# A change to a kernel

A Trainium2 kernel in raw Bass. Each change is traced through the code before it is run; then its result is given, and at the end why.

## The inputs

The reference program's inputs, by name, type and shape:

~~~text
x: float32 [64, 128, 512]
fside_16xSxS_0: float32 [16, 128, 128]
cond_64: float32 [64, 64]
mask_BxS_bk0: bool [64, 128]
mask_BxS_bf1: bool [64, 128]
L0_cond_g_in: float32 [512]
L0_cond_null_attn_bias: float32 [16]
L0_cond_Wq: float32 [512, 1024]
L0_cond_Wkv: float32 [512, 128]
L0_cond_Wo: float32 [1024, 512]
L0_cond_g_out: float32 [512]
L1_cond_g_norm: float32 [512]
L1_cond_Wq: float32 [512, 1024]
L1_cond_Wkv: float32 [512, 128]
L1_cond_q_scale: float32 [64]
L1_cond_k_scale: float32 [64]
L1_cond_null_attn_bias: float32 [16]
L1_cond_w0: float32 [1, 512]
L1_cond_b0: float32 [512]
L1_cond_g0: float32 [512]
L1_cond_w1: float32 [512, 512]
L1_cond_b1: float32 [512]
L1_cond_g1: float32 [512]
L1_cond_w2: float32 [512, 16]
L1_cond_b2: float32 [16]
L1_cond_Wout: float32 [1024, 512]
L1_cond_g_out: float32 [512]
~~~

## The kernel

This version passes the check below. Parts that the changes do not touch are left out, as marked.

~~~python
from contextlib import ExitStack
import concourse.bass as bass
from concourse import mybir
F32 = mybir.dt.float32
F32R = mybir.dt.float32r
U8 = mybir.dt.uint8
ALU = mybir.AluOpType
ACT = mybir.ActivationFunctionType
AX = mybir.AxisListType
P = 128
EPS = 1e-5
NEG = -1e38
NORM_FLOOR = 1e-24
# ... lines 14 to 29 stand in the diff
    eng.wait_ge(sem, value)
def wait_apart(eng, sem, value, passed):
    if not isinstance(value, int):
        eng.wait_ge(sem, value)
# ... lines 34 to 58 stand in the diff
            stage(u)
def row(ap, n):
    return ap.unsqueeze(0).to_broadcast([P, n])
def part(stage, *args):
    return lambda u: stage(u, *args)
HALF = 64
WIDTH = (1 + HALF, 1 + 2 * HALF)
AT = (0, 2 * WIDTH[0])
ROW = 2 * (WIDTH[0] + WIDTH[1])
def block(ap, b):
    return ap[..., AT[b]:AT[b] + 2 * WIDTH[b]].rearrange("... (e w) -> ... e w", w=WIDTH[b])
def by_block(ap, b):
    return ap[:, :].rearrange("p (c b i) -> p b c i", b=2, i=HALF)[:, b, :, :]
def build(nc, x, bias0, null_kv, keep0, keep1, L0, L1, out):
    NB, S, D = x.shape
    H = bias0.shape[0]
    INNER = L0["Wq"].shape[1]
    DH = INNER // H
    KC = D // P
    PAIRS = H // 2
    COLS = INNER + 2 * DH
    HG = 6
    QB = [(0, HG * DH), (HG * DH, 2 * HG * DH), (2 * HG * DH, COLS)]
    QH = [(0, HG), (HG, 2 * HG), (2 * HG, H)]
    Q2 = 2 * HG * DH
    KO, VO = INNER - Q2, INNER - Q2 + DH
    NG = 4
    assert S == P and DH == HALF and H == 4 * NG and D == 512
    ctx = ExitStack()
    with ctx:
        def sb(name, shape, dt=F32, where=ctx):
            return where.enter_context(nc.sbuf_tensor(name, shape, dt))
        def sem(name):
            return ctx.enter_context(nc.semaphore(name))
        psum = ctx.enter_context(nc.psum_tensor("psum", [P, 8, 512], F32))
        Q = [psum[:, b, :] for b in range(3)]
        SP = [psum[:, 3 + b, :] for b in range(2)]
# ... lines 96 to 101 left out
        bias = [sb(f"bias{n}", [P, NG, ROW]) for n in range(2)]
        g_out = [sb(f"g_out{n}", [P, D]) for n in range(2)]
        k_scale = [sb(f"k_scale{n}", [P, 1]) for n in range(2)]
        null_v = sb("null_v", [P, DH])
# ... lines 106 to 116 left out
        setup(nc, ctx, null_kv, bias0, L0, L1, first_loads, dict(
            KC=KC, COLS=COLS, INNER=INNER, DH=DH, H=H, D=D, S=S, PAIRS=PAIRS, NG=NG, w_hi=w_hi, w_lo=w_lo, wo_hi=wo_hi, wo_lo=wo_lo,
            bias=bias, g_out=g_out, k_scale=k_scale, null_v=null_v, null_v_col=null_v_col, ident=ident,
            eps_col=eps_col, root_col=root_col, keys=keys, psum=psum))
        x_res = sb("x_res", [P, D])
        x1 = sb("x1", [P, D])
        x1_res = sb("x1_res", [P, D])
        x_out = sb("x_out", [P, D])
# ... lines 125 to 128 left out
        q_t = sb("q_t", [P, NG, 2, P])
        k_dup = sb("k_dup", [P, 2, DH])
        v_diff = [sb(f"v_diff{n}", [P, DH]) for n in range(2)]
        v_pair = [sb(f"v_pair{n}", [P, 2, DH]) for n in range(2)]
        masked_bias = [sb(f"masked_bias{n}", [P, NG, ROW]) for n in range(2)]
        pad_neg = [sb(f"pad_neg{n}", [P, 1 + S]) for n in range(2)]
        probs = sb("probs", [P, NG, ROW])
        weights = sb("weights", [P, NG, 3, P])
        probs_t = sb("probs_t", [P, NG, 3, P])
# ... lines 138 to 150 left out
        neg_max = sb("neg_max", [P, NG, 2, 2])
        den = sb("den", [P, NG, 2, 2])
        den_inv = sb("den_inv", [P, NG, 2, 2])
        x_res_loaded = sem("x_res_loaded")
        x1_copied, out_stored = sem("x1_copied"), sem("out_stored")
        bn_in_done, mv_in_done, ln_in_done, rstd_in_done = (sem(n) for n in ("bn_in_done", "mv_in_done", "ln_in_done", "rstd_in_done"))
        xn_done, xt_done, x_hi_done, x_lo_done = (sem(n) for n in ("xn_done", "xt_done", "x_hi_done", "x_lo_done"))
        proj_done = [sem(f"proj_done{n}") for n in range(3)]
        q_ready = [sem(f"q_ready{n}") for n in range(3)]
        q_squared = [sem(f"q_squared{n}") for n in range(3)]
        norm_summed = [sem(f"norm_summed{n}") for n in range(3)]
        norm_floored = [sem(f"norm_floored{n}") for n in range(3)]
        norm_ln_done = [sem(f"norm_ln_done{n}") for n in range(3)]
        norm_inv_done = [sem(f"norm_inv_done{n}") for n in range(3)]
        v_pair_zeroed, v_pair_ready = sem("v_pair_zeroed"), sem("v_pair_ready")
        v_pair_loaded = [sem(f"v_pair_loaded{n}") for n in range(2)]
        v_ready, k_ready, kt_done, keys_ready = (sem(n) for n in ("v_ready", "k_ready", "kt_done", "keys_ready"))
        qt_done = [sem(f"qt_done{n}") for n in range(2)]
        qt_copied = [sem(f"qt_copied{n}") for n in range(2)]
        pad_started = sem("pad_started")
        pad_neg_done, masked_bias_done = sem("pad_neg_done"), sem("masked_bias_done")
        scores_done = [sem(f"scores_done{n}") for n in range(NG)]
        biased = [sem(f"biased{n}") for n in range(NG)]
        max_done = [sem(f"max_done{n}") for n in range(NG)]
        exp_done = [sem(f"exp_done{n}") for n in range(NG)]
        den_inv_done = [sem(f"den_inv_done{n}") for n in range(NG)]
        probs_done = [sem(f"probs_done{n}") for n in range(NG)]
        pt_done = [sem(f"pt_done{n}") for n in range(NG)]
        pt_copied = [sem(f"pt_copied{n}") for n in range(NG)]
        values_done = [sem(f"values_done{n}") for n in range(2)]
        o_hi_done = [sem(f"o_hi_done{n}") for n in range(2)]
        o_lo_done = [sem(f"o_lo_done{n}") for n in range(2)]
        y_done, bn_out_done, mv_out_done, ln_out_done, rstd_out_done, y_read = (
            sem(n) for n in ("y_done", "bn_out_done", "mv_out_done", "ln_out_done", "rstd_out_done", "y_read"))
        layer_done = [sem(f"layer_done{n}") for n in range(2)]
        sp_passed, dve_passed, pool_passed = sem("sp_passed"), sem("dve_passed"), sem("pool_passed")
        program = ctx.enter_context(nc.Block())
        @program.sync
# ... lines 189 to 224 stand in the diff
            def transpose_x(u):
                wait(pe, xn_done, u.done)
                wait(pe, keys_ready, u.prev)
                for c in range(KC):
                    t = nc.tensor.transpose(Q[2][:, c * P:(c + 1) * P], xn[:, c * P:(c + 1) * P], ident[:, :])
                t.then_inc(xt_done, 1)
            def project(u, banks):
                for b in banks:
                    if b == 2:
                        wait(pe, x_lo_done, u.done)
                    else:
                        wait(pe, qt_copied[b], u.prev)
                    lo, hi = QB[b]
                    n = 0
                    for xs, ws in ((x_hi, w_hi), (x_hi, w_lo), (x_lo, w_hi)):
                        for c in range(KC):
                            m = nc.tensor.matmul(Q[b][:, 0:hi - lo], xs[:, c * P:(c + 1) * P], ws[u.layer][:, c, lo:hi],
                                                 start=(n == 0), stop=(n == 3 * KC - 1))
                            n += 1
                    m.then_inc(proj_done[b], 1)
            def transpose_k(u):
                wait(pe, k_ready, u.done)
                wait(pe, q_ready[2], u.done)
                nc.tensor.transpose(Q[2][:, 0:P], k_dup[:, :, :].rearrange("p a d -> p (a d)"), ident[:, :]).then_inc(kt_done, 1)
            def transpose_q(u):
                for half in range(2):
                    wait(pe, q_ready[2 * half], u.done)
                    wait(pe, q_ready[1], u.done)
                    rows = Q[half].rearrange("p (g b t i) -> p g b t i", g=2, b=2, t=2)
                    for j in range(4):
                        q = (4 * half + j) * P
                        tr = nc.tensor.transpose(rows[:, j // 2, :, j % 2, :], q_sb[:, q:q + P], ident[:, :])
                    tr.then_inc(qt_done[half], 1)
            def scores(u, groups):
                for g in groups:
                    if g == 0:
                        wait(pe, keys_ready, u.done)
                    wait(pe, qt_copied[g // 2], u.done)
                    if g < 2:
                        wait(pe, pt_copied[g + 2], u.prev)
                    else:
                        wait(pe, biased[g - 2], u.done)
                    for b in range(2):
                        m = nc.tensor.matmul(block(SP[g % 2], b), q_t[:, g, b, :],
                                             keys[u.layer][:, :, 0:WIDTH[b]], start=True, stop=True)
                    m.then_inc(scores_done[g], 1)
            def transpose_p(u, groups):
                for g in groups:
                    wait(pe, probs_done[g], u.done)
                    wait(pe, biased[g + 2] if g < 2 else pt_copied[g - 2], u.done)
                    for k in range(3):
                        t = nc.tensor.transpose(SP[g % 2][:, k * P:(k + 1) * P], weights[:, g, k, :], ident[:, :])
                    t.then_inc(pt_done[g], 1)
            def values(u):
                for b in (1, 0):
                    if b == 1:
                        wait(pe, v_ready, u.done)
                        for g in range(NG):
# ... lines 283 to 292 stand in the diff
            def project_out(u, p):
                if p == 0:
                    for b in range(2):
                        wait(pe, o_hi_done[b], u.done)
                    wait(pe, y_read, u.prev)
                if p == 2:
                    for b in range(2):
                        wait(pe, o_lo_done[b], u.done)
                os, ws = ((o_hi, wo_hi), (o_hi, wo_lo), (o_lo, wo_hi))[p]
                for j in range(PAIRS):
                    m = nc.tensor.matmul(Y[:, 0:D], os[:, j * P:(j + 1) * P], ws[u.layer][:, j, :],
                                         start=(p == 0 and j == 0), stop=(p == 2 and j == PAIRS - 1))
                if p == 2:
                    m.then_inc(y_done, 1)
            def opening(u, v, w):
                run_stages((part(scores, (0, 1)), u), (part(project_out, 0), v), (transpose_x, w),
# ... lines 309 to 324 stand in the diff
                wait(act, ready, u.done)
                nc.scalar.activation(tmp, var, ACT.Ln, bias=eps_col[:, 0:1]).then_inc(between, 1)
                wait(act, between, u.done)
                nc.scalar.activation(res, tmp, ACT.Exp, scale=-0.5).then_inc(finished, 1)
            def rstd_of_input(u):
                root(mv_in[:, 1:2], ln_in[:, :], rstd_in[:, :], mv_in_done, ln_in_done, rstd_in_done, u)
            def rstd_of_output(u):
                root(mv_out[:, 1:2], ln_out[:, :], rstd_out[:, :], mv_out_done, ln_out_done, rstd_out_done, u)
            def split_x(u):
                wait(act, xt_done, u.done)
                nc.scalar.copy(x_hi[:, :], Q[2][:, :]).then_inc(x_hi_done, 1)
            def take_q(u, b):
                if u.layer == 1:
                    return
                lo, hi = QH[b]
                wait(act, proj_done[b], u.done)
                nc.scalar.copy(q_sb[:, lo * DH:hi * DH], Q[b][:, 0:(hi - lo) * DH]).then_inc(q_ready[b], 1)
            def square(u, b):
                if u.layer == 0:
                    return
                lo, hi = QH[b]
                wait(act, proj_done[b], u.done)
                if b == 2:
                    nc.scalar.activation(k_dup[:, 0, :], Q[2][:, KO:KO + DH], ACT.Square, accum_out=norm_sq[:, H:H + 1])
                nc.scalar.activation(q_sb[:, lo * DH:hi * DH], Q[b][:, 0:(hi - lo) * DH], ACT.Square).then_inc(q_squared[b], 1)
            def inverse_root(u, b):
                if u.layer == 0:
                    return
                lo, hi = QH[b]
                hi += (b == 2)
                wait(act, norm_floored[b], u.sdone)
                nc.scalar.activation(norm_ln[:, lo:hi], norm_sq[:, lo:hi], ACT.Ln, scale=NORM_SCALE).then_inc(norm_ln_done[b], 1)
                wait(act, norm_ln_done[b], u.sdone)
                nc.scalar.activation(norm_inv[:, lo:hi], norm_ln[:, lo:hi], ACT.Exp, scale=-0.5,
                                     bias=root_col[:, 0:1]).then_inc(norm_inv_done[b], 1)
            def take_qt(u):
                for half in range(2):
                    wait(act, qt_done[half], u.done)
                    nc.scalar.copy(q_t[:, 2 * half:2 * half + 2, :, :],
                                   Q[half].rearrange("p (g b m) -> p g b m", g=2, b=2)).then_inc(qt_copied[half], 1)
            def exponential(u, groups):
                for g in groups:
                    wait(act, max_done[g], u.done)
                    for b in (1, 0):
                        for e in range(2):
                            s = block(probs[:, g, :], b)[:, e, :]
                            x_ = nc.scalar.activation(s, s, ACT.Exp, bias=neg_max[:, g, b, e:e + 1], accum_out=den[:, g, b, e:e + 1])
                    x_.then_inc(exp_done[g], 1)
            def take_pt(u, groups):
                for g in groups:
                    wait(act, pt_done[g], u.done)
                    nc.scalar.copy(probs_t[:, g, :, :], SP[g % 2][:, 0:3 * P].rearrange("p (k i) -> p k i", k=3)).then_inc(pt_copied[g], 1)
            def split_o(u):
                for b in (1, 0):
# ... lines 379 to 395 stand in the diff
                if u.layer == 0:
                    wait(dve, xa_loaded, u.sdone * 16)
                else:
                    wait(dve, layer_done[0], u.sdone)
                nc.vector.bn_stats(bn_in[:, :], (xa, x1)[u.layer][:, :]).then_inc(bn_in_done, 1)
                wait_apart(dve, bn_in_done, u.done, dve_passed)
                nc.vector.bn_aggr(mv_in[:, :], bn_in[:, :]).then_inc(mv_in_done, 1)
            def normalise(u):
                wait(dve, rstd_in_done, u.done)
                wait(dve, xt_done, u.prev)
                nc.vector.tensor_scalar(xn[:, :], (xa, x1)[u.layer][:, :], mv_in[:, 0:1], rstd_in[:, 0:1], ALU.subtract,
                                        ALU.mult).then_inc(xn_done, 1)
            def split_x(u):
                wait(dve, x_hi_done, u.done)
                nc.vector.tensor_tensor(x_lo[:, :], Q[2][:, :], x_hi[:, :].bitcast(F32), ALU.subtract).then_inc(x_lo_done, 1)
            def take_kv(u):
                kv = Q[2]
                if u.layer == 0:
# ... lines 414 to 421 stand in the diff
                    nc.vector.tensor_copy(q_sb[:, Q2:INNER], kv[:, 0:INNER - Q2]).then_inc(q_ready[2], 1)
            def norms(u, b):
                if u.layer == 0:
                    return
                lo, hi = QH[b]
                wait(dve, q_squared[b], u.sdone)
                nc.vector.tensor_reduce(norm_sq[:, lo:hi], q_sb[:, lo * DH:hi * DH].rearrange("p (h d) -> p h d", d=DH),
                                        AX.X, ALU.add).then_inc(norm_summed[b], 1)
                wait(dve, norm_summed[b], u.sdone)
                hi += (b == 2)
                nc.vector.tensor_scalar(norm_sq[:, lo:hi], norm_sq[:, lo:hi], NORM_FLOOR, None, ALU.max).then_inc(norm_floored[b], 1)
            def unit_q(u, b):
                if u.layer == 0:
                    return
                lo, hi = QH[b]
                wait(dve, norm_inv_done[b], u.sdone)
                if b == 2:
                    nc.vector.tensor_scalar(k_dup[:, :, :], Q[2][:, KO:KO + DH].unsqueeze(1).to_broadcast([P, 2, DH]),
                                            norm_inv[:, H:H + 1], None, ALU.mult).then_inc(k_ready, 1)
                nc.vector.tensor_tensor(q_sb[:, lo * DH:hi * DH].rearrange("p (h d) -> p h d", d=DH),
                                        Q[b][:, 0:(hi - lo) * DH].rearrange("p (h d) -> p h d", d=DH),
                                        norm_inv[:, lo:hi].unsqueeze(2).to_broadcast([P, hi - lo, DH]),
                                        ALU.mult).then_inc(q_ready[b], 1)
            def take_kt(u):
                wait(dve, kt_done, u.done)
                for e in range(2):
                    half = slice(e * DH, (e + 1) * DH)
                    t = nc.vector.tensor_scalar(keys[u.layer][half, e, 1:1 + S], Q[2][half, 0:S], k_scale[u.layer][half, 0:1], None, ALU.mult)
                t.then_inc(keys_ready, 1)
            def add_bias(u, groups):
                for g in groups:
                    if g == 0:
                        wait(dve, masked_bias_done, u.done)
                    wait(dve, scores_done[g], u.done)
                    nc.vector.tensor_tensor(probs[:, g, :], SP[g % 2][:, 0:ROW], masked_bias[u.layer][:, g, :], ALU.add).then_inc(biased[g], 1)
            def row_max(u, groups):
                for g in groups:
                    wait(dve, biased[g], u.done)
                    for b in range(2):
                        m = nc.vector.tensor_reduce(neg_max[:, g, b, :], block(probs[:, g, :], b), AX.X, ALU.max, negate=True)
                    m.then_inc(max_done[g], 1)
            def inverse_sum(u, groups):
                for g in groups:
                    wait(dve, exp_done[g], u.done)
                    nc.vector.reciprocal(den_inv[:, g, :, :], den[:, g, :, :]).then_inc(den_inv_done[g], 1)
            def split_o(u):
                for b in (1, 0):
                    wait(dve, o_hi_done[b], u.done)
                    nc.vector.scalar_tensor_tensor(by_block(o_lo, b), O[b].rearrange("p (c i) -> p c i", i=HALF), null_v_col[:, 0:1],
                                                   by_block(o_hi, b).bitcast(F32), ALU.add, ALU.subtract).then_inc(o_lo_done[b], 1)
            def start_finish(u):
                dst = (x1, x_out)[u.layer]
                wait(dve, y_done, u.done)
                nc.vector.bn_stats(bn_out[:, :], Y[:, 0:D]).then_inc(bn_out_done, 1)
                wait_apart(dve, bn_out_done, u.done, dve_passed)
                nc.vector.bn_aggr(mv_out[:, :], bn_out[:, :]).then_inc(mv_out_done, 1)
                wait(dve, mv_out_done, u.done)
                if u.layer == 0:
                    wait(dve, x1_copied, u.same * 16)
                else:
                    wait(dve, out_stored, u.same * 16)
                nc.vector.scalar_tensor_tensor(dst[:, :], Y[:, 0:D], mv_out[:, 0:1], g_out[u.layer][:, :], ALU.subtract,
                                               ALU.mult).then_inc(y_read, 1)
            def end_finish(u):
                dst, res = (x1, x_res) if u.layer == 0 else (x_out, x1_res)
                wait(dve, rstd_out_done, u.done)
                wait(dve, y_read, u.done)
                wait(dve, x_res_loaded if u.layer == 0 else x1_copied, u.sdone * 16)
                nc.vector.scalar_tensor_tensor(dst[:, :], dst[:, :], rstd_out[:, 0:1], res[:, :], ALU.mult,
                                               ALU.add).then_inc(layer_done[u.layer], 1)
# ... lines 492 to 510 stand in the diff
                nc.gpsimd.memset(pad_neg[n][:, 0:1], 0.0).then_inc(pad_started, 1)
            pool.wait_ge(pad_started, 2)
            def mask_bias(u):
                wait(pool, keep_loaded[u.layer], u.sdone * 16)
                wait_apart(pool, masked_bias_done, u.prev, pool_passed)
                nc.gpsimd.tensor_scalar(pad_neg[u.layer][:, 1:1 + S], keep[u.layer][:, :], -NEG, NEG, ALU.mult, ALU.add).then_inc(pad_neg_done, 1)
                wait(pool, biased[NG - 1], u.before)
                wait(pool, pad_neg_done, u.done)
                for b in (1, 0):
                    for half in range(2):
                        gs = slice(2 * half, 2 * half + 2)
                        m = nc.gpsimd.tensor_tensor(block(masked_bias[u.layer][:, gs, :], b), block(bias[u.layer][:, gs, :], b),
# ... lines 523 to 530 stand in the diff
                        w = weights[:, g, 0:2, :] if b == 1 else weights[:, g, 2, :].rearrange("p (e k) -> p e k", e=2)
# ... lines 532 to 540 stand in the diff
        v[n] for n in ("w_hi", "w_lo", "wo_hi", "wo_lo", "bias", "g_out", "k_scale", "keys"))
    null_v, null_v_col, ident, eps_col, root_col, psum = (
        v[n] for n in ("null_v", "null_v_col", "ident", "eps_col", "root_col", "psum"))
    layers = (L0, L1)
    diagonals = nc.dram_tensor("diagonals", [H, 2 * S], F32, kind="Internal").ap()
    with ExitStack() as scratch:
        def sb(name, shape, dt=F32):
            return scratch.enter_context(nc.sbuf_tensor(name, shape, dt))
        def sem(name):
            return ctx.enter_context(nc.semaphore(name))
        RAW = 7
        raw = sb("raw", [P, RAW, COLS])
        g_in = [sb(f"g_in{n}", [P, KC]) for n in range(2)]
        null_k = sb("null_k", [P, DH])
        null_k_col = sb("null_k_col", [P, 1])
        null_bias = [sb(f"null_bias{n}", [P, H]) for n in range(2)]
        scale_col = sb("scale_col", [P, 2])
        nk_sq = sb("nk_sq", [P, DH])
        nk = sb("nk", [P, 4])
        rows = sb("rows", [P, 5, D])
        h = sb("h", [P, D])
        sig = sb("sig", [P, D])
        h_t = sb("h_t", [P, D])
        w1 = sb("w1", [P, KC, D])
        w2 = sb("w2", [P, KC, H])
        b2 = sb("b2", [P, H])
        bn = sb("bn", [P, 6])
        mv = sb("mv", [P, 2])
        rs = sb("rs", [P, 2])
        pos = sb("pos", [P, 1])
        neg_tile = sb("neg_tile", [H, S])
        flip = sb("flip", [P, P])
        diag_sb = sb("diag_sb", [P, H])
        diag_t = sb("diag_t", [H, S])
        null_loaded, gain_loaded, rest_loaded, rows_loaded, w1_loaded = (
# ... lines 576 to 583 left out
        diag_loaded = [sem(f"diag_loaded{c}") for c in range(NG)]
        halves = [slice(e * DH, (e + 1) * DH) for e in range(2)]
        null_loads = [(null_k[:, :], row(null_kv[0], DH))]
# ... lines 587 to 591 left out
        rest_loads = [(null_v[:, :], row(null_kv[1], DH))]
        rest_loads += [(g_out[n][:, :], row(L["g_out"], D)) for n, L in enumerate(layers)]
        for g in range(NG):
# ... lines 595 to 604 left out
        def split_piece(i):
            kind, n, c = pieces[i]
            slot = raw[:, i % RAW, :]
            if kind == "in":
                return slot, w_hi[n][:, c, :], w_lo[n][:, c, :]
            flat = lambda t: t[n][:, 2 * c:2 * c + 2, :].rearrange("p a d -> p (a d)")
            return slot[:, 0:2 * D], flat(wo_hi), flat(wo_lo)
        def wait_piece(eng, i):
            eng.wait_ge(raw_loaded[i % RAW], 32 * (i // RAW + 1))
        def wait_lo(eng, i):
            eng.wait_ge(lo_done[lo_engine[i]], sum(e == lo_engine[i] for e in lo_engine[:i + 1]))
# ... lines 616 to 622 left out
        def start(eng, loads, loaded):
            for dst, src in loads:
                eng.dma_start(dst, src, allow_slow_non_contiguous=True).then_inc(loaded, 16)
        with nc.Block() as program:
            marks = {}
            @program.vector
            def _(dve):
# ... lines 630 to 636 left out
                def low_part(i):
# ... lines 638 to 642 left out
                    if kind == "in":
                        V.scalar_tensor_tensor(lo, src, g_in[n][:, c:c + 1], hi.bitcast(F32), ALU.mult,
                                               ALU.subtract).then_inc(lo_done["dve"], 1)
                    else:
                        V.tensor_tensor(lo, src, hi.bitcast(F32), ALU.subtract).then_inc(lo_done["dve"], 1)
                def statistics(layer, gain):
                    step(V.bn_stats(bn[:, :], h[:, :]))
                    step(V.bn_aggr(mv[:, :], bn[:, :]), f"statistics {layer}")
                    step(V.scalar_tensor_tensor(h[:, :], h[:, :], mv[:, 0:1], gain, ALU.subtract, ALU.mult))
# ... lines 652 to 684 left out
                step(V.memset(k_scale[0][:, :], DH ** -0.5))
# ... lines 686 to 710 left out
            def _(sp):
                start(sp, null_loads, null_loaded)
                for i, (kind, n, c) in enumerate(pieces):
                    if i == 5:
                        start(sp, w1_loads, w1_loaded)
                    if i == IN:
                        start(sp, rest_loads, rest_loaded)
                    if i >= RAW:
                        wait_lo(sp, i - RAW)
                    L, slot, loaded = layers[n], i % RAW, raw_loaded[i % RAW]
                    if kind == "in":
                        sp.dma_start(raw[:, slot, 0:INNER], L["Wq"][c * P:(c + 1) * P, :]).then_inc(loaded, 16)
                        sp.dma_start(raw[:, slot, INNER:INNER + 2 * DH], L["Wkv"][c * P:(c + 1) * P, :]).then_inc(loaded, 16)
                    else:
                        for k in range(2):
                            j = 2 * c + k
                            sp.dma_start(raw[:, slot, k * D:(k + 1) * D], L["Wo"][j * P:(j + 1) * P, :]).then_inc(loaded, 16)
                for dst, src, loaded in first_loads:
                    sp.dma_start(dst, src).then_inc(loaded, 16)
            @program.scalar
            def _(act):
# ... lines 732 to 753 left out
                def exponential(layer):
# ... lines 755 to 760 left out
                phases = {0: lambda: rstd(0), 1: lambda: exponential(0), 4: lambda: rstd(1), 5: lambda: exponential(1),
# ... lines 762 to 764 left out
                for what, k in order:
# ... lines 766 to 770 left out
                    if k == sum(between) + 1:
                        act.wait_ge(diag_stored, 32)
                        for g in range(NG):
# ... lines 774 to 778 left out
                for g in range(NG):
# ... lines 780 to 782 left out
            def _(pool):
# ... lines 784 to 799 left out
                for half in halves:
                    for b in range(2):
                        for e in range(2):
                            pool.wait_ge(causal_done, selected) if selected else None
                            selected += 1
                            square = block(bias[0][half, :, :], b)[:, :, e, 1 + b * HALF:]
                            nc.gpsimd.affine_select(out=square, in_=square, compare_op=ALU.is_ge, fill=NEG, base=0,
                                                    pattern=[[0, NG], [-1, HALF]], channel_multiplier=1).then_inc(causal_done, 1)
                pool.wait_ge(causal_done, selected)
                for i, engine in enumerate(lo_engine):
                    if engine == "pool":
                        src, hi, lo = split_piece(i)
                        pool.wait_ge(hi_done, i + 1)
                        nc.gpsimd.tensor_tensor(lo, src, hi.bitcast(F32), ALU.subtract).then_inc(lo_done["pool"], 1)
            @program.tensor
            def _(pe):
# ... lines 816 to 836 left out
                for g in range(NG):
# ... lines 838 to 865 left out
~~~

## The check

Each version is built for the chip and then run in the instruction-level simulator with its race detector on. The run must end, and the outputs must be finite and agree with the reference within bounds. A version can fail by a data race, a semaphore race, a deadlock, NaN or inf, wrong values, a read of memory that it has not written, or a refusal by the build. The simulator fills memory that was never written with NaN and refuses most reads of bytes that still belong to an earlier tile. The race detector takes semaphore waits and drains, with what follows from them, as order. Queue order serves between TensorE's matmuls and transposes, except in the row-tile case below; on another engine it does not order a compute instruction's write after an earlier compute instruction's read, whatever the distance. It also counts as data races, when nothing orders them, two engines on one PSUM bank and 32-partition quadrant, reads included; two matmuls from different row tiles of one tiling mode into one bank and quadrant; and two Pool instructions in which different Q7 cores both read or both write the same 16 partitions, the cores being counted from each operand's start partition. A wait on an engine's compute instruction covers its earlier compute instructions. Most reads of SBUF or PSUM bytes last written under another tensor's name are refused, padding included.

## Change 1, to the kernel above

~~~diff
--- before.py
+++ after.py
@@ -14,16 +14,16 @@
 NORM_SCALE = 2.0 ** 16
 LN_NORM_ROOT = 8 * 0.6931471805599453
 class Unit:
-    def __init__(self, layer, batch, done, prev, same, sdone, before):
-        self.layer, self.batch, self.done, self.prev, self.same, self.sdone, self.before = (
-            layer, batch, done, prev, same, sdone, before)
+    def __init__(self, layer, batch, done, prev, same, sdone, before, side, vdone):
+        self.layer, self.batch, self.done, self.prev, self.same, self.sdone, self.before, self.side, self.vdone = (
+            layer, batch, done, prev, same, sdone, before, side, vdone)
 def static_unit(layer, batch, nb):
     def number(b):
         if layer == 0:
             return 0 if b == 0 else 2 * b - 1
         return 2 * b + 2 if b < nb - 1 else 2 * nb - 1
     u = number(batch)
-    return Unit(layer, batch, u + 1, u, batch, batch + 1, number(batch - 1) + 1 if batch else 0)
+    return Unit(layer, batch, u + 1, u, batch, batch + 1, number(batch - 1) + 1 if batch else 0, (u + 1) % 2, u // 2 + 1)
 def wait(eng, sem, value):
     if isinstance(value, int) and value <= 0:
         return
@@ -34,25 +34,30 @@
         eng.sem_inc(passed, 1)
     else:
         wait(eng, sem, value)
-def run_units(eng, body, nb):
+def run_units(eng, begin, early, late, meet, nb):
     A = lambda a: static_unit(0, a, nb)
     B = lambda b: static_unit(1, b, nb)
-    body(None, None, A(0), None, None)
-    body(A(0), None, A(1), None, None)
-    body(A(1), A(0), A(2), None, B(0))
-    body(A(2), A(1), A(3), B(0), B(1))
+    begin(A(0))
+    early(None, None, A(0), A(1))
+    early(A(0), None, A(1), None)
+    meet(A(1), A(0), B(0), A(2))
+    early(B(0), A(1), A(2), B(1))
+    late(A(2), B(0), B(1), A(3))
     with eng.Fori(3, nb - 1) as i:
         twice = {k: eng.snap(i * 2 + k) for k in range(-3, 3)}
         once = {k: eng.snap(i + k) for k in (-2, -1, 1, 2)}
         once[0] = i
-        a, a_prev, a_next = (Unit(0, once[k], twice[2 * k], twice[2 * k - 1], once[k], once[k + 1], twice[2 * k - 2] if k > -1 else None)
+        a, a_prev, a_next = (Unit(0, once[k], twice[2 * k], twice[2 * k - 1], once[k], once[k + 1], twice[2 * k - 2] if k > -1 else None, 0, once[k])
                              for k in (0, -1, 1))
-        b_old = Unit(1, once[-2], twice[-1], twice[-2], once[-2], once[-1], twice[-3])
-        b_new = Unit(1, once[-1], twice[1], twice[0], once[-1], once[0], twice[-1])
-        body(a, a_prev, a_next, b_old, b_new)
-    body(A(nb - 1), A(nb - 2), None, B(nb - 3), B(nb - 2))
-    body(None, A(nb - 1), None, B(nb - 2), B(nb - 1))
-    body(None, None, None, B(nb - 1), None)
+        b_old = Unit(1, once[-2], twice[-1], twice[-2], once[-2], once[-1], twice[-3], 1, once[0])
+        b_new = Unit(1, once[-1], twice[1], twice[0], once[-1], once[0], twice[-1], 1, once[1])
+        early(b_old, a_prev, a, b_new)
+        late(a, b_old, b_new, a_next)
+    early(B(nb - 3), A(nb - 2), A(nb - 1), B(nb - 2))
+    late(A(nb - 1), B(nb - 3), B(nb - 2), None)
+    meet(B(nb - 2), A(nb - 1), B(nb - 1), None)
+    late(B(nb - 1), B(nb - 2), None, None)
+    late(None, B(nb - 1), None, None)
 def run_stages(*stages):
     for stage, u in stages:
         if u:
@@ -189,36 +194,36 @@
         def _(sp):
             def load_xa(batch):
                 sp.dma_start(xa[:, :], x[batch]).then_inc(xa_loaded, 16)
+            def load_x_res(batch):
+                sp.dma_start(x_res[:, :], x[batch]).then_inc(x_res_loaded, 16)
             def load_keep(layer, batch):
                 src = (keep0, keep1)[layer][batch]
                 sp.dma_start(keep[layer][:, :], row(src, S)).then_inc(keep_loaded[layer], 16)
             def copy_v(u):
                 wait_apart(sp, v_ready, u.done, sp_passed)
-                sp.dma_start(v_pair[u.layer][DH:P, 1, :], v_diff[u.layer][0:DH, :]).then_inc(v_pair_loaded[u.layer], 16)
-            def body(a, a_prev, a_next, b_old, b_new):
-                if a and a_next:
-                    wait_apart(sp, xn_done, a.done, sp_passed)
-                    load_xa(a.batch + 1)
-                    wait_apart(sp, pad_neg_done, a.done, sp_passed)
-                    load_keep(0, a.batch + 1)
-                if a:
-                    copy_v(a)
-                if a_prev:
-                    wait_apart(sp, layer_done[0], a_prev.sdone, sp_passed)
-                if a:
-                    sp.dma_start(x_res[:, :], x[a.batch]).then_inc(x_res_loaded, 16)
-                if b_new:
-                    copy_v(b_new)
-                if b_old:
-                    wait_apart(sp, layer_done[1], b_old.sdone, sp_passed)
-                    sp.dma_start(out[b_old.batch], x_out[:, :]).then_inc(out_stored, 16)
-                if b_new:
+                sp.dma_start(v_pair[u.side][DH:P, 1, :], v_diff[u.side][0:DH, :]).then_inc(v_pair_loaded[u.side], 16)
+            def last(u):
+                return isinstance(u.batch, int) and u.batch == NB - 1
+            def load_next(u):
+                if u.layer == 0 and not last(u):
+                    wait_apart(sp, xn_done, u.done, sp_passed)
+                    load_xa(u.batch + 1)
+                if not last(u):
+                    wait_apart(sp, pad_neg_done, u.done, sp_passed)
+                    load_keep(u.layer, u.batch + 1)
+            def finish(u):
+                wait_apart(sp, layer_done[u.layer], u.sdone, sp_passed)
+                if u.layer == 0:
+                    if not last(u):
+                        load_x_res(u.batch + 1)
+                else:
+                    sp.dma_start(out[u.batch], x_out[:, :]).then_inc(out_stored, 16)
+                if (u.layer == 1 and not last(u)) or (u.layer == 0 and isinstance(u.batch, int) and u.batch == 0):
                     sp.dma_start(x1_res[:, :], x1[:, :]).then_inc(x1_copied, 16)
-                    if not (isinstance(b_new.batch, int) and b_new.batch == NB - 1):
-                        wait_apart(sp, pad_neg_done, b_new.done, sp_passed)
-                        load_keep(1, b_new.batch + 1)
+            def slot(u, v, w, n):
+                run_stages((load_next, w), (copy_v, w), (finish, v))
             sp.wait_ge(v_pair_zeroed, 2)
-            run_units(sp, body, NB)
+            run_units(sp, lambda u: load_x_res(u.batch), slot, slot, slot, NB)
             sp.wait_ge(out_stored, 16 * NB)
         @program.tensor
         def _(pe):
@@ -283,10 +288,10 @@
                             wait(pe, pt_copied[g], u.done)
                     else:
                         wait(pe, v_pair_ready, u.done)
-                        wait(pe, v_pair_loaded[u.layer], u.sdone * 16)
+                        wait(pe, v_pair_loaded[u.side], u.vdone * 16)
                     wait(pe, o_lo_done[b], u.prev)
                     for e in range(2):
-                        v = v_diff[u.layer][:, :] if b == 1 else v_pair[u.layer][:, e, :]
+                        v = v_diff[u.side][:, :] if b == 1 else v_pair[u.side][:, e, :]
                         m = nc.tensor.matmul(O[b][e * DH:(e + 1) * DH, :], v, probs_t[:, :, e if b == 1 else 2, :],
                                              start=True, stop=True)
                     m.then_inc(values_done[b], 1)
@@ -309,16 +314,22 @@
                            (part(project_out, 1), v), (part(scores, (2, 3)), u))
             def closing(u, w):
                 run_stages((transpose_k, w), (transpose_q, w), (values, u))
-            def body(a, a_prev, a_next, b_old, b_new):
-                opening(b_old, a_prev, a)
-                run_stages((part(project_out, 2), a_prev), (part(project, (2,)), a), (part(transpose_p, (0, 1)), b_old),
-                           (part(project, (0, 1)), a), (part(transpose_p, (2, 3)), b_old))
-                closing(b_old, a)
-                opening(a, b_old, b_new)
-                run_stages((part(project, (2, 0, 1)), b_new), (part(transpose_p, (0, 1)), a),
-                           (part(project_out, 2), b_old), (part(transpose_p, (2, 3)), a))
-                closing(a, b_new)
-            run_units(pe, body, NB)
+            def early(u, v, w, n):
+                opening(u, v, w)
+                run_stages((part(project_out, 2), v), (part(project, (2,)), w), (part(transpose_p, (0, 1)), u),
+                           (part(project, (0, 1)), w), (part(transpose_p, (2, 3)), u))
+                closing(u, w)
+            def late(u, v, w, n):
+                opening(u, v, w)
+                run_stages((part(project, (2, 0, 1)), w), (part(transpose_p, (0, 1)), u),
+                           (part(project_out, 2), v), (part(transpose_p, (2, 3)), u))
+                closing(u, w)
+            def meet(u, v, w, n):
+                run_stages((part(scores, (0, 1)), u), (part(project_out, 0), v), (part(project_out, 1), v),
+                           (part(project_out, 2), v), (part(scores, (2, 3)), u), (transpose_x, w),
+                           (part(project, (2, 0, 1)), w), (part(transpose_p, (0, 1, 2, 3)), u))
+                closing(u, w)
+            run_units(pe, lambda u: None, early, late, meet, NB)
         @program.scalar
         def _(act):
             def root(var, tmp, res, ready, between, finished, u):
@@ -379,17 +390,25 @@
                     wait(act, values_done[b], u.done)
                     nc.scalar.activation(by_block(o_hi, b), O[b].rearrange("p (c i) -> p c i", i=HALF), ACT.Identity,
                                          bias=null_v_col[:, 0:1]).then_inc(o_hi_done[b], 1)
-            def body(a, a_prev, a_next, b_old, b_new):
-                run_stages((part(exponential, (0,)), b_old), (split_x, a), (part(exponential, (1, 2)), b_old),
-                           (rstd_of_output, a_prev), (part(exponential, (3,)), b_old),
-                           (part(take_pt, (0, 1)), b_old), (part(take_q, 0), a), (rstd_of_input, b_new), (part(take_q, 1), a),
-                           (part(take_pt, (2, 3)), b_old), (take_qt, a), (split_o, b_old))
-                run_stages((part(exponential, (0,)), a), (split_x, b_new), (part(exponential, (1, 2)), a),
-                           (part(square, 2), b_new), (part(exponential, (3,)), a), (part(inverse_root, 2), b_new),
-                           (part(square, 0), b_new), (part(inverse_root, 0), b_new), (part(square, 1), b_new),
-                           (rstd_of_input, a_next), (part(take_pt, (0, 1)), a), (part(inverse_root, 1), b_new),
-                           (part(take_pt, (2, 3)), a), (take_qt, b_new), (rstd_of_output, b_old), (split_o, a))
-            run_units(act, body, NB)
+            def early(u, v, w, n):
+                run_stages((part(exponential, (0,)), u), (split_x, w), (part(exponential, (1, 2)), u),
+                           (rstd_of_output, v), (part(exponential, (3,)), u),
+                           (part(take_pt, (0, 1)), u), (part(take_q, 0), w), (rstd_of_input, n), (part(take_q, 1), w),
+                           (part(take_pt, (2, 3)), u), (take_qt, w), (split_o, u))
+            def unit_queries(u, w):
+                run_stages((part(inverse_root, 2), w), (part(square, 0), w), (part(square, 1), w), (part(inverse_root, 0), w),
+                           (part(take_pt, (0, 1)), u), (part(inverse_root, 1), w), (part(take_pt, (2, 3)), u))
+            def late(u, v, w, n):
+                run_stages((part(exponential, (0,)), u), (split_x, w), (part(exponential, (1, 2)), u),
+                           (part(square, 2), w), (part(exponential, (3,)), u))
+                unit_queries(u, w)
+                run_stages((rstd_of_input, n), (take_qt, w), (rstd_of_output, v), (split_o, u))
+            def meet(u, v, w, n):
+                run_stages((part(exponential, (0, 1)), u), (rstd_of_output, v), (part(exponential, (2,)), u),
+                           (rstd_of_input, w), (part(exponential, (3,)), u), (split_x, w), (part(square, 2), w))
+                unit_queries(u, w)
+                run_stages((take_qt, w), (split_o, u), (rstd_of_input, n))
+            run_units(act, rstd_of_input, early, late, meet, NB)
         @program.vector
         def _(dve):
             def input_statistics(u):
@@ -414,8 +433,8 @@
                     wait(dve, proj_done[2], u.done)
                 else:
                     wait(dve, q_squared[2], u.sdone)
-                nc.vector.tensor_tensor(v_diff[u.layer][:, :], kv[:, VO:VO + DH], null_v[:, :], ALU.subtract).then_inc(v_ready, 1)
-                nc.vector.tensor_tensor(v_pair[u.layer][0:DH, 0, :], kv[0:DH, VO:VO + DH], null_v[0:DH, :],
+                nc.vector.tensor_tensor(v_diff[u.side][:, :], kv[:, VO:VO + DH], null_v[:, :], ALU.subtract).then_inc(v_ready, 1)
+                nc.vector.tensor_tensor(v_pair[u.side][0:DH, 0, :], kv[0:DH, VO:VO + DH], null_v[0:DH, :],
                                         ALU.subtract).then_inc(v_pair_ready, 1)
                 if u.layer == 0:
                     nc.vector.tensor_copy(k_dup[:, :, :], kv[:, KO:KO + DH].unsqueeze(1).to_broadcast([P, 2, DH])).then_inc(k_ready, 1)
@@ -492,19 +511,31 @@
             def opening(u, v, w):
                 run_stages((part(add_bias, (0, 1)), u), (part(row_max, (0, 1)), u), (split_o, v), (split_x, w),
                            (part(inverse_sum, (0, 1)), u), (part(add_bias, (2, 3)), u), (part(row_max, (2, 3)), u))
-            def body(a, a_prev, a_next, b_old, b_new):
-                opening(b_old, a_prev, a)
-                run_stages((start_finish, a_prev), (part(inverse_sum, (2,)), b_old), (take_kv, a), (end_finish, a_prev),
-                           (part(inverse_sum, (3,)), b_old), (input_statistics, b_new), (normalise, b_new), (take_kt, a))
-                opening(a, b_old, b_new)
-                run_stages((take_kv, b_new), (part(norms, 2), b_new), (part(inverse_sum, (2,)), a), (part(unit_q, 2), b_new),
-                           (part(inverse_sum, (3,)), a), (part(norms, 0), b_new), (input_statistics, a_next),
-                           (part(unit_q, 0), b_new), (part(norms, 1), b_new), (normalise, a_next), (part(unit_q, 1), b_new),
-                           (start_finish, b_old), (take_kt, b_new), (end_finish, b_old))
+            def begin(u):
+                run_stages((input_statistics, u), (normalise, u))
+            def early(u, v, w, n):
+                opening(u, v, w)
+                run_stages((start_finish, v), (part(inverse_sum, (2,)), u), (take_kv, w), (end_finish, v),
+                           (part(inverse_sum, (3,)), u), (input_statistics, n), (normalise, n), (take_kt, w))
+            def unit_queries(w):
+                run_stages((part(norms, 0), w), (part(norms, 1), w), (part(unit_q, 0), w), (part(unit_q, 1), w))
+            def late(u, v, w, n):
+                opening(u, v, w)
+                run_stages((take_kv, w), (part(norms, 2), w), (part(inverse_sum, (2,)), u), (part(unit_q, 2), w),
+                           (part(inverse_sum, (3,)), u))
+                unit_queries(w)
+                run_stages((input_statistics, n), (start_finish, v), (take_kt, w), (normalise, n), (end_finish, v))
+            def meet(u, v, w, n):
+                run_stages((part(add_bias, (0, 1)), u), (part(row_max, (0, 1)), u), (split_o, v), (part(inverse_sum, (0, 1)), u),
+                           (start_finish, v), (part(add_bias, (2, 3)), u), (end_finish, v), (input_statistics, w),
+                           (part(row_max, (2, 3)), u), (normalise, w), (part(inverse_sum, (2, 3)), u), (split_x, w),
+                           (take_kv, w), (part(norms, 2), w), (part(unit_q, 2), w))
+                unit_queries(w)
+                run_stages((take_kt, w), (input_statistics, n), (normalise, n))
             for n in range(2):
                 nc.vector.memset(v_pair[n][:, :, :], 0.0).then_inc(v_pair_zeroed, 1)
             dve.wait_ge(v_pair_zeroed, 2)
-            run_units(dve, body, NB)
+            run_units(dve, begin, early, late, meet, NB)
         @program.gpsimd
         def _(pool):
             for n in range(2):
@@ -523,8 +554,8 @@
                                                     pad_neg[u.layer][:, 0:WIDTH[b]].unsqueeze(1).unsqueeze(1).to_broadcast([P, 2, 2, WIDTH[b]]),
                                                     ALU.add)
                 m.then_inc(masked_bias_done, 1)
-            def divide(u):
-                for g in range(NG):
+            def divide(u, groups):
+                for g in groups:
                     wait(pool, den_inv_done[g], u.done)
                     for b in (1, 0):
                         n = HALF * (b + 1)
@@ -532,9 +563,9 @@
                         m = nc.gpsimd.tensor_tensor(w, block(probs[:, g, :], b)[:, :, 1:1 + n],
                                                     den_inv[:, g, b, :].unsqueeze(2).to_broadcast([P, 2, n]), ALU.mult)
                     m.then_inc(probs_done[g], 1)
-            def body(a, a_prev, a_next, b_old, b_new):
-                run_stages((mask_bias, a), (divide, b_old), (mask_bias, b_new), (divide, a))
-            run_units(pool, body, NB)
+            def slot(u, v, w, n):
+                run_stages((part(divide, (0, 1)), u), (mask_bias, w), (part(divide, (2, 3)), u))
+            run_units(pool, lambda u: None, slot, slot, slot, NB)
 def setup(nc, ctx, null_kv, bias0, L0, L1, first_loads, v):
     KC, COLS, INNER, DH, H, D, S, PAIRS, NG = (v[n] for n in ("KC", "COLS", "INNER", "DH", "H", "D", "S", "PAIRS", "NG"))
     w_hi, w_lo, wo_hi, wo_lo, bias, g_out, k_scale, keys = (
~~~

### Trace

1. Hunks in order.
- `Unit`, `static_unit`: new fields `side`, `vdone`.
- `run_units`: `begin(u)`, and slots `early/late/meet`, each `(u, v, w, n)`.
- SP: `load_x_res` at begin, `load_next`, `copy_v` by side, `finish`.
- PE: `values` picks `v_diff`/`v_pair` and `v_pair_loaded` by side; new `meet`.
- ACT: `unit_queries` moves `square 1` ahead of `inverse_root 0`; new `meet`.
- DVE: `take_kv` by side; reordered `late`; new `begin`, `meet`.
- Pool: `divide` split around `mask_bias`.

2. Numbering. `number` gives A0=0, A1=1, B0=2, A2=3, B1=4, A3=5 and finally A(nb-1)=2nb-3, B(nb-2)=2nb-2, B(nb-1)=2nb-1. `side=(u+1)%2`: A0 1, A1 0, B0 1, A2 0, B1 1, last B 0. `vdone=u//2+1`: A0 1, A1 1, B0 2, A2 2, B1 3, A3 3. In the loop, `a` at i=3 has side 0 and vdone `once[0]`=3; b_old=B1 has `once[0]`=3; b_new=B2 (u=6) has `once[1]`=4. Side 0 gets nb-1 A units, then the last B with vdone nb. All counts agree with the DMAs per semaphore.

3. Does slot order keep unit order? w runs A0, A1, B0 (meet), A2, B1, then A3, B2 in the loop, then A(nb-1), B(nb-2), B(nb-1) (meet). u lags by one, v by two. Input roots run A0 (begin), A1, B0 (in meet as w), A2 (meet n), B1, A3; the last B in its meet. Thus `mv_in_done`, `rstd_in_done`, `xn_done` count in unit order on DVE and ACT alike.

4. Can `take_kv(w)` overwrite `v_diff[side]` still read by unit w-2? PE issues `values(v)` one slot before `project(w)`, and DVE waits `proj_done[2]`, or `q_squared[2]`, which ACT increments after it. A completed wait on PE covers its earlier matmuls. The DMA that read `v_diff[0:DH]` was awaited by those matmuls through `v_pair_loaded[u.side]`. The next DMA into `v_pair` waits `v_ready` of w, after the same chain. Zeros elsewhere come from the memsets over both sides, awaited by `sp.wait_ge(v_pair_zeroed, 2)`. Closed.

5. x1 and x1_res. `finish(A0)` issues copy 1; `finish(B(b))` issues copy b+2 for b<nb-1. `start_finish(A(b))` wants b*16: A1 needs copy 1 (the earlier slot), A2 needs copy 2 from `finish(B0)`, one slot earlier. `end_finish(B(b))` wants (b+1)*16: B0 copy 1, B1 copy 2. The final B wants nb copies: 1+(nb-1). At `finish(B0)` x1 holds A1, since SP already waited `layer_done[0]` for A1. A2's overwrite follows the wait on copy 2. Does it also follow `normalise(B1)`'s read? `y_done` of A2 comes from PE after `transpose_x(B1)`, which waited `xn_done`. Ordered.

6. x_res. The begin load is batch 0; `finish(A(b))` loads b+1 after `layer_done[0]`, so the reader is finished; `end_finish` wants `sdone*16`: 16, 32, ... The last load is batch nb-1 at `finish(A(nb-2))`. The early load could touch bytes of setup's scratch; the `v_pair` memsets DVE issues at the same point also land in tensors allocated after setup, and SP waits for them. How the setup block ends its in-flight work lies partly in omitted lines.

7. Does SP starve anybody? In slot A0: `xn_done` 1, xa 1, `pad_neg_done` 1, keep 1, copy. DVE's `input_statistics(A1)` wants 32, which that load gives. Slot A1 waits `pad_neg_done` 2; Pool reaches it after `divide(0,1)` of A0, which needs `exp_done` 0 and 1 and, through DVE's opening, `split_x(A1)`; `xn_done` 2 came in the previous slot. Stats for A2 (meet) want 48, issued in slot A1. In `late` stats for A3 want xa from slot A2. No SP wait needs a later SP command.

8. Pool's wait inside a slot: `wait(pool, biased[NG - 1], u.before)`. For A1, before=1 is A0, which is u in that slot; for B(nb-1), before=2nb-1 is B(nb-2), again u. Cycle? `add_bias(2,3)` needs scores 2 and 3 and, in the meet, `start_finish(v)`; none needs `mask_bias(w)` or `divide(2,3)`. `transpose_p` 2 and 3 come after on PE. The mask then proceeds, and `divide(2,3)` follows. No cycle. Its `pad_neg` rewrite is held by `masked_bias_done` at prev.

9. The first meet (u=A1, v=A0, w=B0). ACT: exp 0,1; output root waits `mv_out_done`; DVE `start_finish(A0)` needs `y_done`, which PE posts after `o_lo_done` from DVE's earlier `split_o`. DVE `end_finish` gets the root, then stats(B0), then `row_max(2,3)`; ACT exp 2, then `rstd_of_input(B0)`, exp 3. `normalise` has the root; `transpose_x`, ACT `split_x`, DVE `split_x`, project 2, square 2, `take_kv`, `norms 2` follow. `inverse_root 2` then feeds `unit_q 2`. The last meet is the same, with `layer_done[0]` equal to nb after its own `end_finish`.

10. The reordered tail. ACT: square 0, square 1, `inverse_root 0`, `take_pt(0,1)`, `inverse_root 1`. DVE: norms 0, norms 1, unit_q 0, unit_q 1. norms 1 needs square 1, issued before `inverse_root 0`. `take_pt(0,1)` needs only transposes 0 and 1, which PE issues after project; their `biased[g+2]` and `probs_done` are earlier. Banks: `unit_q(b)` reads Q[b] only after `norm_inv_done[b]`, which follows `square(b)`; `transpose_q` half 0 waits q_ready 0 and 1, so PE writes bank 0 with no reader left. `take_kt` waits `kt_done`. No bank overlap.

11. Score banks in the meet. `transpose_p` 0 and 1 wait `biased` 2 and 3, so DVE's reads have ended; 2 and 3 wait `pt_copied` 0 and 1. Next-slot scores wait `pt_copied` 2 and 3 at prev. `weights` reuse follows `scores_done` of the new unit, hence the old transposes. The hazard is met.

12. Single-buffer statistics: `mv_in` is rewritten for n after `split_x(w)` waited `x_hi_done`, which follows `xn_done(w)`; in the meet A2's stats also come after B0's `split_x`. ACT's `ln_in` and `rstd_in` rewrites wait `mv_in_done(n)`, covering DVE's earlier read. `xn` waits `xt_done` at prev.

13. Tail slots: `late(B(nb-1), B(nb-2), None, None)` skips None stages, ACT's `unit_queries(u, None)` still runs `take_pt`, and `start_finish` has `out_stored` from the preceding B finish. The final `late` finishes B(nb-1), and SP waits 16*NB.

14. Weighing: no fault met. The riskiest new accesses are the `v_diff[u.side]` rewrites, closed by `wait(dve, proj_done[2], u.done)` and `wait(dve, q_squared[2], u.sdone)`; next, the mask wait within a slot, closed by step 8. Residual doubt lies in omitted setup lines. The forecast is a pass.

Verdict before the run: it passes the check (chance of passing: 85 in 100).

### Result

The version passed the check. It also gave the right result on a Trainium2 chip.

## Why change 1 passed

A near version failed with a data race:

~~~text
RaceCondition: Single-core race (core 0)
WRITE(v_diff0) without proper synchronization with prior op READ(v_diff0) that updates v_pair_loaded0 to 16, but this WRITE only waited on v_pair_loaded0 >= 0. The prior op is SDMA packets on HWDGE queue of SP (qSPDynamicHW) engines 0,1,2,3,4,5,6,7,8,9,10,11,12,13,14,15 (#69 on engine 0).
Prior Instruction I-462 :  SP DMACopy wait:S[v_ready]>=1 out=[dt.float32@v_pair0_set+8256:[[128, 64], [1, 64]]] in=[dt.float32@v_diff0_set:[[64, 64], [1, 64]]] queue=qSPDynamicHW mode=Copy oob_is_err=True cce_op=AluOpType.bypass single_packet=False ant_dge_precooked=False  update:S[v_pair_loaded0]+=16
[cut]
~~~

From that version to this one:

~~~diff
--- before.py
+++ after.py
@@ -15,7 +15,7 @@
 LN_NORM_ROOT = 8 * 0.6931471805599453
 class Unit:
-    def __init__(self, layer, batch, done, prev, same, sdone, before):
-        self.layer, self.batch, self.done, self.prev, self.same, self.sdone, self.before = (
-            layer, batch, done, prev, same, sdone, before)
+    def __init__(self, layer, batch, done, prev, same, sdone, before, side, vdone):
+        self.layer, self.batch, self.done, self.prev, self.same, self.sdone, self.before, self.side, self.vdone = (
+            layer, batch, done, prev, same, sdone, before, side, vdone)
 def static_unit(layer, batch, nb):
     def number(b):
@@ -24,5 +24,5 @@
         return 2 * b + 2 if b < nb - 1 else 2 * nb - 1
     u = number(batch)
-    return Unit(layer, batch, u + 1, u, batch, batch + 1, number(batch - 1) + 1 if batch else 0)
+    return Unit(layer, batch, u + 1, u, batch, batch + 1, number(batch - 1) + 1 if batch else 0, (u + 1) % 2, u // 2 + 1)
 def wait(eng, sem, value):
     if isinstance(value, int) and value <= 0:
@@ -48,8 +48,8 @@
         once = {k: eng.snap(i + k) for k in (-2, -1, 1, 2)}
         once[0] = i
-        a, a_prev, a_next = (Unit(0, once[k], twice[2 * k], twice[2 * k - 1], once[k], once[k + 1], twice[2 * k - 2] if k > -1 else None)
+        a, a_prev, a_next = (Unit(0, once[k], twice[2 * k], twice[2 * k - 1], once[k], once[k + 1], twice[2 * k - 2] if k > -1 else None, 0, once[k])
                              for k in (0, -1, 1))
-        b_old = Unit(1, once[-2], twice[-1], twice[-2], once[-2], once[-1], twice[-3])
-        b_new = Unit(1, once[-1], twice[1], twice[0], once[-1], once[0], twice[-1])
+        b_old = Unit(1, once[-2], twice[-1], twice[-2], once[-2], once[-1], twice[-3], 1, once[0])
+        b_new = Unit(1, once[-1], twice[1], twice[0], once[-1], once[0], twice[-1], 1, once[1])
         early(b_old, a_prev, a, b_new)
         late(a, b_old, b_new, a_next)
@@ -202,5 +202,5 @@
             def copy_v(u):
                 wait_apart(sp, v_ready, u.done, sp_passed)
-                sp.dma_start(v_pair[u.layer][DH:P, 1, :], v_diff[u.layer][0:DH, :]).then_inc(v_pair_loaded[u.layer], 16)
+                sp.dma_start(v_pair[u.side][DH:P, 1, :], v_diff[u.side][0:DH, :]).then_inc(v_pair_loaded[u.side], 16)
             def last(u):
                 return isinstance(u.batch, int) and u.batch == NB - 1
@@ -289,8 +289,8 @@
                     else:
                         wait(pe, v_pair_ready, u.done)
-                        wait(pe, v_pair_loaded[u.layer], u.sdone * 16)
+                        wait(pe, v_pair_loaded[u.side], u.vdone * 16)
                     wait(pe, o_lo_done[b], u.prev)
                     for e in range(2):
-                        v = v_diff[u.layer][:, :] if b == 1 else v_pair[u.layer][:, e, :]
+                        v = v_diff[u.side][:, :] if b == 1 else v_pair[u.side][:, e, :]
                         m = nc.tensor.matmul(O[b][e * DH:(e + 1) * DH, :], v, probs_t[:, :, e if b == 1 else 2, :],
                                              start=True, stop=True)
@@ -434,6 +434,6 @@
                 else:
                     wait(dve, q_squared[2], u.sdone)
-                nc.vector.tensor_tensor(v_diff[u.layer][:, :], kv[:, VO:VO + DH], null_v[:, :], ALU.subtract).then_inc(v_ready, 1)
-                nc.vector.tensor_tensor(v_pair[u.layer][0:DH, 0, :], kv[0:DH, VO:VO + DH], null_v[0:DH, :],
+                nc.vector.tensor_tensor(v_diff[u.side][:, :], kv[:, VO:VO + DH], null_v[:, :], ALU.subtract).then_inc(v_ready, 1)
+                nc.vector.tensor_tensor(v_pair[u.side][0:DH, 0, :], kv[0:DH, VO:VO + DH], null_v[0:DH, :],
                                         ALU.subtract).then_inc(v_pair_ready, 1)
                 if u.layer == 0:
~~~

The change could most easily have broken at the V operands, single-buffered per layer before it. The unit order is unchanged, but the half of a body without a new unit `w` that stood between A0 and A1, and between the last two B units, is gone, so two units of one layer now take adjacent slots. With `v_diff[u.layer]`, A1's `take_kv` would rewrite `v_diff0` in the slot right after A0's `copy_v` read it. PE issues `values(A0)`, which holds the wait on `v_pair_loaded`, only in `closing`, after `project(A1)`, so `proj_done[2]` of A1 carries no order from that DMA.

The near version shows this. SP's DMA I-462, `wait:S[v_ready]>=1`, reads `v_diff0`, and a later write of `v_diff0` "only waited on v_pair_loaded0 >= 0". The writer is cut off in the message; by the code it is the DVE subtract of A1, since in the printed code only `take_kv` writes `v_diff`.

The lines that keep it right are `(u + 1) % 2` for `side` and `v_diff[u.side]`. Consecutive units take opposite buffers, so a buffer is rewritten two units later. By then `values(v)`, with `wait(pe, v_pair_loaded[u.side], u.vdone * 16)`, stands in PE's earlier slot, before `project(w)`. `vdone` counts the DMAs per side. The rule comes from the check's race detector: waits make order.

The trace in hindsight. Step 4 decided it, with step 2's counts: the rewrite comes two units later, after PE's wait on the DMA. Step 4 did not say why layer indexing would fail, though the slots of step 3, A0 then A1 with u one behind, show it. Step 5 holds at "A1 needs copy 1 (the earlier slot)": `finish(A0)` stands in the same slot as `start_finish(A0)`, and A1's `start_finish` comes in the next one. Steps 6 and 14 left doubt over omitted setup lines; the pass settles it for the simulator, and the stated chip run gave the right result.

To carry over. When a reordering makes units of one kind adjacent, check whether each buffer indexed by kind is rewritten before a wait covering the previous unit's DMA read, and recount the semaphore per buffer if the index changes.
